# A change to a kernel

A Trainium2 kernel in Tile. Each change is traced through the code before it is run; then its result is given, and at the end why.

## The inputs

The reference program's inputs, by name, type and shape:

~~~text
x: float32 [2, 256, 256]
ctx_1024: float32 [2, 4096, 256]
mask_BxS2_bk0: bool [2, 4096]
mask_BxS2_ik0: int32 [2, 4096]
L0_xattn_Wq: float32 [256, 256]
L0_xattn_bq: float32 [256]
L0_xattn_Wk: float32 [256, 256]
L0_xattn_bk: float32 [256]
L0_xattn_Wv: float32 [256, 256]
L0_xattn_bv: float32 [256]
L0_xattn_Wo: float32 [256, 256]
L0_xattn_bo: float32 [256]
L0_attn_scale1: float32 [256]
L0_attn_scale2: float32 [256]
L0_attn_gamma: float32 [256]
L0_attn_qkv_w: float32 [768, 256]
L0_attn_proj_w: float32 [256, 256]
L0_attn_proj_b: float32 [256]
L0_attn_conv1_w: float32 [512, 256]
L0_attn_conv1_b: float32 [512]
L0_attn_conv2_w: float32 [256, 512]
L0_attn_conv2_b: float32 [256]
L0_ffn_w1_w: float32 [1024, 256]
L0_ffn_w1_s: float32 [1024]
L0_ffn_w2_w: float32 [1024, 256]
L0_ffn_w2_s: float32 [1024]
L0_ffn_h1_w: float32 [1024, 1024]
L0_ffn_h1_s: float32 [1024]
L0_ffn_h2_w: float32 [1024, 1024]
L0_ffn_h2_s: float32 [1024]
L0_ffn_w3_w: float32 [256, 1024]
L0_ffn_w3_s: float32 [256]
L1_xattn_Wq: float32 [256, 256]
L1_xattn_bq: float32 [256]
L1_xattn_Wk: float32 [256, 256]
L1_xattn_bk: float32 [256]
L1_xattn_Wv: float32 [256, 256]
L1_xattn_bv: float32 [256]
L1_attn_Wq: float32 [256, 256]
L1_attn_Wk: float32 [256, 256]
L1_attn_Wv: float32 [256, 256]
L1_attn_gamma: float32 [1]
L1_ffn_gate_w: float32 [8, 256]
L1_ffn_w_gate: float32 [8, 128, 256]
L1_ffn_w_up: float32 [8, 128, 256]
L1_ffn_w_down: float32 [8, 256, 128]
L2_xattn_Wq: float32 [256, 256]
L2_xattn_bq: float32 [256]
L2_xattn_Wk: float32 [256, 256]
L2_xattn_bk: float32 [256]
L2_xattn_Wv: float32 [256, 256]
L2_xattn_bv: float32 [256]
L2_attn_W_k: float32 [256, 256]
L2_attn_W_v: float32 [256, 256]
L2_attn_W_o: float32 [256, 256]
L2_ffn_router_w: float32 [256, 8]
L2_ffn_router_b: float32 [8]
L2_ffn_routed_w1: float32 [8, 256, 128]
L2_ffn_routed_w3: float32 [8, 256, 128]
L2_ffn_routed_w2: float32 [8, 128, 256]
L2_ffn_shared_w1: float32 [2, 256, 128]
L2_ffn_shared_w3: float32 [2, 256, 128]
L2_ffn_shared_w2: float32 [2, 128, 256]
L3_xattn_q_w: float32 [256, 256]
L3_xattn_q_b: float32 [256]
L3_xattn_k_w: float32 [256, 256]
L3_xattn_k_b: float32 [256]
L3_xattn_v_w: float32 [256, 256]
L3_xattn_v_b: float32 [256]
L3_attn_Wq: float32 [256, 256]
L3_attn_Wk: float32 [256, 256]
L3_attn_Wv: float32 [512, 256]
L3_attn_Wg: float32 [512, 256]
L3_attn_Wo: float32 [256, 512]
L3_attn_gnorm_w: float32 [128]
L3_ffn_wq: float32 [256, 256]
L3_ffn_bq: float32 [256]
L3_ffn_wk: float32 [256, 256]
L3_ffn_bk: float32 [256]
L3_ffn_wv: float32 [256, 256]
L3_ffn_bv: float32 [256]
L3_ffn_wo: float32 [256, 256]
L3_ffn_bo: float32 [256]
L3_ffn_ln1_g: float32 [256]
L3_ffn_ln1_b: float32 [256]
L3_ffn_ln2_g: float32 [256]
L3_ffn_ln2_b: float32 [256]
L3_ffn_wr: float32 [256, 8]
L3_ffn_w1: float32 [8, 256, 1024]
L3_ffn_b1: float32 [8, 1024]
L3_ffn_w2: float32 [8, 1024, 256]
L3_ffn_b2: float32 [8, 256]
~~~

## The kernel

This version passes the check below. Parts that the changes do not touch are left out, as marked.

~~~python
from contextlib import ExitStack, contextmanager
import numpy as np
import concourse.bacc as bacc
import concourse.bass as bass
import concourse.tile as tile
from concourse import mybir
from concourse.bass_utils import run_bass_kernel_spmd
F32 = mybir.dt.float32
F32R = mybir.dt.float32r
U8 = mybir.dt.uint8
I32 = mybir.dt.int32
AF = mybir.ActivationFunctionType
ALU = mybir.AluOpType
AX = mybir.AxisListType
PSUM = bass.MemoryType.PSUM
DRAM = bass.MemoryType.DRAM
P = 128
B, S, D, L = 2, 256, 256, 4096
# ... lines 19 to 28 left out
def half_swapped(w):
    return np.roll(w.reshape(4, 2, 32, -1), 1, axis=1).reshape(w.shape)
# ... lines 31 to 167 left out
    slot = np.broadcast_to(p.astype(np.float32), (P, P))
# ... lines 169 to 193 left out
    at, places = 0, {}
# ... lines 195 to 198 left out
COL_AT, NCOL = _places([(n, k) for n, k, _ in COLS])
ROW_AT, NROW = _places([(n, k) for n, k, _ in ROWS])
CONST_AT, NCONST = _places([(n, c.shape[1]) for n, c in _consts()])
def host_arrays(a):
    w = np.zeros((len(SLOTS), P, SLOT), np.float32)
    for i, parts in enumerate(SLOTS):
        at = 0
        for _, r, n, layout in parts:
# ... lines 207 to 213 left out
    return {
# ... lines 215 to 221 left out
        "rows": np.concatenate([a[key].reshape(-1) for _, _, key in ROWS])[None, :],
        "consts": np.ascontiguousarray(np.concatenate([c for _, c in _consts()], axis=1)),
    }
class Pair:
    def __init__(self, h, l, both=None):
        self.h, self.l, self.both = h, l, both
    def __getitem__(self, at):
        return Pair(self.h[at], self.l[at])
    def rearrange(self, *a, **k):
        return Pair(self.h.rearrange(*a, **k), self.l.rearrange(*a, **k))
# ... lines 232 to 234 left out
class Lane:
    def __init__(self, top, name, side):
        self.top, self.name, self.side = top, name, side
        self.tc, self.nc, self.ins = top.tc, top.nc, top.ins
        self.sm = top.ctx.enter_context(self.tc.tile_pool(name=f"{name}sm", bufs=2))
        self.n, self.flip = 0, 0
        self.mm_tags, self.mm_turn = ["mm"], 0
        self.score_tags, self.score_turn = [(self, "mm")], 0
        self.mm_from = None
    def t(self, pool, shape, tag, dt=F32, **k):
        self.n += 1
        return pool.tile(shape, dt, tag=tag, name=f"{self.name}{tag}_{self.n}", **k)
    def t2(self, pool, shape, tag, **k):
        both = self.t(pool, [shape[0], 2] + list(shape[1:]), tag, F32R, **k)
        return Pair(both[:, 0], both[:, 1], both)
    @contextmanager
    def pool(self, name, **k):
        with self.tc.tile_pool(name=f"{self.name}{name}", side=self.side, **k) as pool:
            yield pool
    def mm(self):
        if self.mm_from is not None:
            return self.mm_from()
        self.mm_turn = (self.mm_turn + 1) % len(self.mm_tags)
        return self.t(self.ps, [P, 512], self.mm_tags[self.mm_turn])
    def mm2(self):
        return self.mm().rearrange("p (a n) -> p a n", a=2)
    @staticmethod
    def slot(name):
        return next((i, s) for i, s in enumerate(SLOTS) if s[0][0] == name)
    def weights(self, *names, lo=None):
# ... lines 265 to 267 left out
        used = sum(r * n for _, r, n, _ in parts)
# ... lines 269 to 272 left out
        got, at = [], 0
        for _, r, n, _ in parts:
# ... lines 275 to 278 left out
    def weights_in(self, pool):
        self.wp, own = pool, self.wp
        yield
        self.wp = own
    def weights_plain(self, name, pool):
        i, ((_, r, n, _),) = self.slot(name)
# ... lines 285 to 288 left out
        at = COL_AT[name][0] + i
        return self.top.cols[:, at : at + n]
    def row(self, name, pool, tag=None):
        at, n = ROW_AT[name]
        r = self.t(pool, [P, n], tag or f"row_{name}", bufs=1)
        self.nc.sync.dma_start(r, self.ins["rows"][0:1, at : at + n].to_broadcast([P, n]))
        return r
    def const(self, pool, name):
        at, n = CONST_AT[name]
# ... lines 298 to 320 left out
    def mm3(self, out, a, b, start, stop, tie=lambda inst: None):
        for i, (x, y) in enumerate(((a.h, b.h), (a.h, b.l), (a.l, b.h))):
            tie(self.nc.tensor.matmul(out, lhsT=x, rhs=y, start=start and i == 0, stop=stop and i == 2))
# ... lines 324 to 348 left out
        ps = self.mm2()
# ... lines 350 to 371 left out
        ps = self.mm2()
# ... lines 373 to 377 left out
        ps = self.mm2()
# ... lines 379 to 384 left out
        ps = self.proj_t(w, xT, 0)
# ... lines 386 to 394 left out
    def add_rows(self, x, row, pool, tag="xb"):
        xb = self.t(pool, [P, 2, D], tag, bufs=1)
        self.nc.gpsimd.tensor_tensor(xb, x, self.pair(row), ALU.add)
        return xb
    def dram(self, shape, name):
        return self.t(self.top.dram, shape, name)
    ADD = 3 * HD
    def to_dram(self, pair, dst):
        self.nc.sync.dma_start(dst.rearrange("r m p n -> p r m n"), pair.both.bitcast(F32))
    def rows_from(self, x, at, n, src, step=1):
        to = x[at : at + step * (n - 1) + 1 : step].bitcast(F32)
        self.nc.sync.dma_start(to, src.bitcast(F32) if src.dtype == F32R else src)
    def stack(self, x, src, heads, parts, at=0, step=1):
# ... lines 408 to 414 left out
        for at, k in ones:
# ... lines 416 to 418 left out
    def shift_rows(self, mp, nm, qs, step=1):
        nc, n = self.nc, nm.shape[2]
        both = self.t(self.sm, [P, 2, 2, n], f"sh_both{n}", F32R)
        nc.vector.tensor_copy(both[:, :, 0, :], nm)
        nc.vector.tensor_sub(both[:, :, 1, :], nm, both[:, :, 0, :].bitcast(F32))
        both = both.bitcast(F32)
        def rest(tie=lambda inst: None):
            ps = self.mm()
            for t in range(2):
                tie(nc.tensor.transpose(ps[: 2 * n, t * P : (t + 1) * P], both[:, t, :, :].rearrange("p a j -> p (a j)"), self.top.eye))
# ... lines 429 to 433 left out
    def mh_scores(self, mp, keys, queries, scale, tie=lambda inst: None):
        nc = self.nc
        p = self.t(mp, [P, GRP, S], "p", bufs=self.p_bufs)
        for a in range(0, GRP, 2):
            ps = self.score()
            for j in range(2):
                tie(nc.tensor.matmul(ps[:, j, :], lhsT=keys(a + j), rhs=queries(a + j), start=True, stop=True))
            self.last_exp = nc.scalar.activation(p[:, a : a + 2, :], ps, AF.Exp, scale=scale)
        return p
    def mh_values(self, p, v, acc, start, stop, after=None, tie=lambda inst: None):
        for j in range(GRP):
            inst = self.nc.tensor.matmul(acc[STRIP * j : STRIP * j + v(j).shape[1], :S], lhsT=v(j), rhs=p[:, j, :], start=start, stop=stop)
            tie(inst)
# ... lines 447 to 449 left out
    def score(self):
        self.score_turn = (self.score_turn + 1) % len(self.score_tags)
        lane, tag = self.score_tags[self.score_turn]
        return lane.t(lane.ps, [P, 512], tag).rearrange("p (a n) -> p a n", a=2)
    def mh_finish(self, g, acc, o, full=True):
# ... lines 455 to 462 left out
        def rest(tie=lambda inst: None):
            ps = self.mm()
            for t in range(2):
                tie(nc.tensor.transpose(ps[:, t * P : (t + 1) * P], oT[:, t * P : (t + 1) * P], self.top.eye))
# ... lines 467 to 489 left out
class Perceiver:
    def __init__(self, ctx, tc, ins, out):
        self.ctx, self.tc, self.nc, self.ins, self.out = ctx, tc, tc.nc, ins, out
        pool = lambda name, **k: ctx.enter_context(tc.tile_pool(name=name, **k))
# ... lines 494 to 504 left out
    CK = 256
    def x_queries(self, n, x):
        k, nc = self.a, self.nc
        pre, scale = f"x{n}", (1.0 / 16.0, 1.0, 4.0)[n]
        wq, wk = k.weights(f"{pre}.wq", f"{pre}.wk")
        qkT = self.x.t2(self.xq, [P, 2, S], "qkT", bufs=2)
        qb, fill = (self.x.t(self.x.sm, [P, 2], tag) for tag in ("qb", "fill"))
        with k.pool("xq", bufs=1) as ap:
            xnT = k.transposed(k.layernorm(x, ap), ap, "xnT")
            qf = k.t(ap, [P, 2, S], "qf")
            ps = k.proj_t(wq, xnT, 0)
            for m in range(2):
                nc.scalar.activation(qf[:, m, :], ps[:, m, :], AF.Identity, bias=k.col(f"{pre}.bq", m))
            qT = k.t2(ap, [P, 2, S], "qT")
            k.split(qT, qf)
            k.split(qkT, k.proj_t(wk, qT, 0), scale=scale)
            psb = k.mm()
            for i in range(2):
                for c in range(2):
                    nc.tensor.matmul(psb[:, i : i + 1], lhsT=qf[:, c, i * P : (i + 1) * P], rhs=k.col(f"{pre}.bk", c), start=c == 0, stop=c == 1)
            nc.vector.tensor_scalar(qb, psb[:, :2], scale, None, ALU.mult)
            if n == 0:
                nc.vector.tensor_scalar(fill, qb, -1.0, -1.0e9, ALU.mult, ALU.add)
        return qkT, qb, fill
    def xattn_mean(self, xp, n, b, queries):
# ... lines 530 to 537 left out
        tie = Turns(self.tc).put
        raw, kx, vx, gone, score, exps, turned = {}, {}, {}, {}, {}, {}, {}
        least, most, total, o = ([None, None] for _ in range(4))
# ... lines 541 to 555 left out
        def parts(name, got, u):
            got[u] = []
            for h, r in enumerate(raw.pop((name, u))):
                both = k.t(xp, [P, 2, 2, self.CK], name, F32R, bufs=self.KV_BUFS[name])
                x = Pair(both[:, 0], both[:, 1])
# ... lines 561 to 566 left out
        def scores(i):
# ... lines 568 to 581 left out
            for h in range(n_h):
                for c in range(2):
                    k.mm3(score[i][:, h * self.CK : (h + 1) * self.CK], qkT[:, c, q * P : (q + 1) * P], kx[u][h][:, c, :], c == 0, c == 1, tie)
            if q == 1 and u in prep:
                self.prep(xp, b, u, kx[u], *w3)
        def greatest(i):
            u, q = divmod(i, 2)
            if masked:
                tie(nc.vector.copy_predicated(score[i], gone[u], fill[:, q : q + 1].to_broadcast([P, self.UN])))
            nm = k.t(k.sm, [P, 1], f"nm{q}")
            tie(nc.vector.tensor_reduce(nm, score[i], axis=AX.X, op=ALU.max, negate=True))
            if u:
                tie(nc.vector.tensor_scalar(nm, nm, least[q], None, ALU.min))
            least[q] = nm
        def exponents(i):
            u, q = divmod(i, 2)
            p, su = k.t(xp, [P, self.UN], "p", bufs=2), k.t(k.sm, [P, 1], f"su{q}", bufs=4)
            tie(nc.scalar.activation(p, score.pop(i), AF.Exp, bias=least[q], accum_out=su))
            top, down = k.t(k.sm, [P, 1], f"top{q}"), None
            tie(nc.vector.tensor_scalar(top, least[q], -1.0, qb[:, q : q + 1], ALU.mult, ALU.add))
            if u:
                down = k.t(k.sm, [P, 1], f"down{q}")
                tie(nc.scalar.activation(down, top, AF.Exp, bias=most[q], scale=-1.0))
            most[q], exps[i] = top, (p, su, down)
        def turn(i):
            p, pst = exps[i][0], k.t(k.ps, [P, 512], "mm")
            for t in range(n_t):
                tie(nc.tensor.transpose(pst[:, t * P : (t + 1) * P], p[:, t * P : (t + 1) * P], self.eye))
            turned[i] = k.t2(xp, [P, self.UN], "pT", bufs=2)
            tie(nc.scalar.copy(turned[i].h, pst))
            return lambda: tie(nc.vector.tensor_sub(turned[i].l, pst, turned[i].h))
        def values(i):
            u, q = divmod(i, 2)
            (_, su, down), pT = exps.pop(i), turned.pop(i)
            acc = k.t(k.ps, [P, 512], "mm")[:, :D]
            for t in range(n_t):
                k.mm3(acc, pT[:, t * P : (t + 1) * P], vx[u][t // 2][:, t % 2, :], t == 0, t == n_t - 1, tie)
            if u == 0:
                o[q], total[q] = k.t(xp, [P, D], f"o{q}", bufs=1), su
                tie(nc.vector.tensor_copy(o[q], acc))
            else:
                tie(nc.vector.tensor_scalar(su, total[q], down, su, ALU.mult, ALU.add))
                tie(nc.vector.scalar_tensor_tensor(o[q], o[q], down, acc, ALU.mult, ALU.add))
                total[q] = su
        steps = 2 * n_u
        for i in range(steps + 2):
            rest = lambda: None
            if i < steps:
                scores(i)
            if 1 <= i <= steps:
                rest = turn(i - 1)
            if i < steps:
                greatest(i)
            rest()
            if i < steps:
# ... lines 637 to 639 left out
        ps = k.mm2()
# ... lines 641 to 649 left out
    def xattn(self, xp, n, b, x, queries):
# ... lines 651 to 654 left out
        if n == 0:
            wv, wo = k.weights("x0.wv", "x0.wo")
            xb = k.add_rows(x, k.row("x0.bo", xp, "bias"), xp, "xn")
            oT = k.proj_t_split(wv, oT, xp, "kvk", bias="x0.bv", bufs=2)
            w = wo
        else:
            (w,) = k.weights(f"{pre}.wv")
            xb = k.add_rows(x, k.row(f"{pre}.bv", xp, "bias"), xp, "xn")
        nc.vector.tensor_add(y, k.proj(w, oT), xb)
        return y
    def prep_alone(self, xp, b, units, bufs=None):
# ... lines 666 to 670 left out
        for u in units:
            kx = []
            for h in range(self.UN // self.CK):
                at = b * L + u * self.UN + h * self.CK
                both = k.t(xp, [P, 2, 2, self.CK], "kx", F32R, bufs=bufs or self.KV_BUFS["kx"])
                kx.append(Pair(both[:, 0], both[:, 1]))
# ... lines 677 to 679 left out
            k.mm_tags = ["mm", "mm", "pr"]
            self.prep(xp, b, u, kx, *w3, bufs=1 if bufs else 2)
            k.mm_tags = ["pr"]
    def prep(self, xp, b, u, kx, wk, wv, bufs=2):
        k, nc = self.x, self.nc
        for m in range(2):
            ps = k.mm()
# ... lines 687 to 715 left out
    def l0_attn(self, k, b, x, wp=None):
# ... lines 717 to 722 left out
        with k.pool("a0", bufs=1) as ap:
# ... lines 724 to 728 left out
            xb = k.add_rows(xn, bp, ap)
# ... lines 730 to 736 left out
            for i in range(2):
                ps = k.mm()
# ... lines 739 to 755 left out
            for i in range(2):
                ps = k.mm()
# ... lines 758 to 773 left out
            nc.vector.tensor_add(y, u, xb)
# ... lines 775 to 829 left out
    def tanh_half(self, g, ps, m=None):
# ... lines 831 to 837 left out
    def l1_attn(self, b, x):
        k, nc = self.a, self.nc
        wq, wk = k.weights("a1.wq", "a1.wk")
        (wv,) = k.weights("a1.wv")
        with k.pool("a1", bufs=1) as ap:
            gamma = k.row("a1.gamma", ap)
            xn = k.layernorm(x, ap)
            xnT = k.transposed(xn, ap, "xnT")
            fT = k.proj_t_split(wq, xnT, ap, "fT")
            gT = k.proj_t_split(wk, xnT, ap, "gT")
            h = k.t2(ap, [P, 2, D], "h")
            k.split(h, k.proj(wv, xnT))
            base = k.t(ap, [P, 2, D], "base")
            nc.gpsimd.tensor_tensor(base, x, xn, ALU.add)
            out = self.new_x(b)
            ps = k.proj([fT[:, c, :] for c in range(2)], gT)
            nm = k.t(k.sm, [P, 2], "nm2")
            nc.vector.tensor_reduce(nm, ps, axis=AX.X, op=ALU.max, negate=True)
            p = k.t(ap, [P, 2, S], "p")
            su = k.t(k.sm, [P, 2], "su2")
            for t in range(2):
                nc.scalar.activation(p[:, t, :], ps[:, t, :], AF.Exp, bias=nm[:, t : t + 1], accum_out=su[:, t : t + 1])
            ri = k.t(k.sm, [P, 2], "ri2")
            nc.vector.reciprocal(ri, su)
            pT = k.transposed(p, ap, "pT")
            pso = k.proj([h[:, s, :] for s in range(2)], pT)
            u = k.t(ap, [P, 2, D], "u")
            for t in range(2):
                nc.vector.tensor_scalar(u[:, t, :], pso[:, t, :], ri[:, t : t + 1], gamma, ALU.mult, ALU.mult)
            nc.gpsimd.tensor_tensor(out, u, base, ALU.add)
        return out
    def logits(self, k, xnT, gate, bias=None, out=None):
        w = k.col(gate, 0, 16).rearrange("p (c e) -> p c e", c=2)
        ps = k.mm()[:, :16].rearrange("p (t e) -> p t e", t=2)
# ... lines 872 to 881 left out
    def wide(v):
        return v.unsqueeze(2).to_broadcast([P, v.shape[1], 8])
    def first_max(self, v, tag, hot=None):
        k, nc, nt = self.a, self.nc, v.shape[1]
        mx = k.t(k.sm, [P, nt], f"fm{nt}_{tag}")
        nc.vector.reduce_max(mx, v, axis=AX.X)
        at = k.t(k.sm, [P, nt, 8], f"fm{nt}_at")
        nc.vector.tensor_tensor(at, v, self.wide(mx), ALU.is_equal)
        nc.vector.tensor_mul(at, at, self.first.unsqueeze(1).to_broadcast([P, nt, 8]))
        most = k.t(k.sm, [P, nt], f"fm{nt}_most")
        nc.vector.reduce_max(most, at, axis=AX.X)
        if hot is None:
            hot = k.t(k.sm, [P, nt, 8], f"fm{nt}_hot_{tag}")
        nc.vector.tensor_tensor(hot, at, self.wide(most), ALU.is_equal)
# ... lines 896 to 901 left out
    def along(self, fp, g):
        k, nc = self.a, self.nc
        ps = k.mm()
# ... lines 905 to 923 left out
            nc.vector.scalar_tensor_tensor(u, psu, 0.5, g, ALU.mult, ALU.mult)
        else:
            nc.gpsimd.tensor_tensor(g, g, gate, ALU.mult)
            nc.vector.tensor_mul(u, psu, g)
        k.split(h, u)
    def experts_weights(self, g, u, d):
        k = self.a
        wg, wu = [None, None], [None, None]
        for i in range(2):
            (wg[i],) = k.weights(f"{g}.{i}")
            (wu[i],) = k.weights(f"{u}.{i}")
        return wg, wu, lambda: k.weights(f"{d}.0")[0] + k.weights(f"{d}.1")[0]
    def l1_ffn(self, b, x):
        k, nc = self.a, self.nc
        wg, wu, wd = self.experts_weights("f1.wg", "f1.wu", "f1.wd")
        with k.pool("f1", bufs=2) as fp:
            xn = k.layernorm(x, fp)
            xf = k.t(fp, [P, 2, S], "xf", bufs=1)
            k.copy(xf, k.transpose2(xn, 0))
            top, hot = self.first_max(self.logits(k, xf, "f1.gate"), "a")
            gates = self.along(fp, hot)
            rw = k.t(k.sm, [P, 2], "rw")
            nc.scalar.activation(rw, top, AF.Tanh, scale=0.5)
            nc.vector.tensor_scalar(rw, rw, 0.5, 0.5, ALU.mult, ALU.add)
            xs = k.t(fp, [P, 2, D], "xs", bufs=1)
            for i in range(2):
                nc.vector.tensor_scalar(xs[:, i, :], xn[:, i, :], rw[:, i : i + 1], None, ALU.mult)
            xsT = k.transposed(xs, fp, "xsT")
            h = k.t2(fp, [P, 8, S], "h", bufs=1)
            for e in range(0, 8, 2):
                self.glu(fp, h[:, e : e + 2, :], wg[e // 4], wu[e // 4], xsT, e % 4, gates[:, e : e + 2, :])
# ... lines 955 to 962 stand in the diff
            xnT = k.transposed(k.layernorm(x, ap), ap, "xnT")
            sel = k.const(ap, "sq").rearrange("p (m h) -> p m h", m=2)
            diag = k.const(ap, "diag")
            k.mh_tiles(ap)
            ks = [k.stack_tile(ap, f"k{i}", S, [(k.ADD, 2)]) for i in range(2)]
            qs = [k.stack_tile(ap, f"q{i}", S, [(k.ADD + 2, 2)]) for i in range(2)]
            qT = k.t2(ap, [P, 2, S], "qT")
            sq = k.t(ap, [P, 2, S], "o")
            ps = k.proj_t(wk, xnT, 0)
            nc.scalar.activation(sq, ps, AF.Square)
            k.split(qT, ps)
            q_d = k.dram([2, 2, P, S], f"a2q{b}")
            k.to_dram(qT, q_d)
            ps = k.mm()
            for m in range(2):
                nc.tensor.matmul(ps[:HEADS, :S], lhsT=sel[:, m, :], rhs=sq[:, m, :], start=m == 0, stop=m == 1)
            sqs = k.t2(ap, [HEADS, S], "sqs")
            k.split(sqs, ps[:HEADS, :S])
            sqd = k.dram([2, HEADS, S], f"a2s{b}")
            for i, part in enumerate((sqs.h, sqs.l)):
                nc.sync.dma_start(sqd[i], part.bitcast(F32))
            v = k.t(ap, [P, 2, HEADS, STRIP], "v")
            nc.gpsimd.memset(v, 0.0)
            nc.gpsimd.memset(v[:, :, :, HD], 1.0)
            k.copy(v[:, :, :, :HD], k.proj(wk, xnT).rearrange("p t (h d) -> p t h d", d=HD))
            bd = k.t(ap, [P, 2, P], "bd")
            ps = k.mm2()
            for c in range(2):
                for d in range(2):
                    k.mm3(ps[:, c, :], wk[d][:, c * P : (c + 1) * P], wv[d], d == 0, d == 1)
            for c in range(2):
# ... lines 994 to 997 left out
            for g in range(4):
                k4, q4 = ks[g % 2], qs[g % 2]
                g4 = slice(GRP * g, GRP * g + GRP)
                k.stack(k4, q_d, g4, k.KEYS)
                k.stack(q4, q_d, g4, k.QUERIES)
                k.rows_from(q4, k.ADD, 2, sqd[:, g4, :])
                k.rows_from(k4, k.ADD + 2, 2, sqd[:, g4, :])
                acc = k.mm()
                ps = [k.mh_scores(ap, lambda j: k4[:, j, t * P : (t + 1) * P], lambda j: q4[:, j, :], 0.5) for t in range(2)]
# ... lines 1007 to 1018 left out
    def l2_ffn(self, b, x):
        k, nc = self.a, self.nc
        s1, s3 = k.weights("f2.s1", "f2.s3")
        (s2,) = k.weights("f2.s2")
        w1, w3, w2 = self.experts_weights("f2.w1", "f2.w3", "f2.w2")
        with k.pool("f2", bufs=2) as fp:
            br = k.row("f2.br", fp)
            xf = k.t(fp, [P, 2, S], "xf", bufs=1)
            xnT = k.transposed(k.layernorm(x, fp), fp, "xnT", plain=xf)
            lg = self.logits(k, xf, "f2.gate", bias=br)
            v1, hot1 = self.first_max(lg, "a")
            v2, hot2 = self.first_max(self.without(lg, hot1), "b")
            d = k.t(k.sm, [P, 2], "gd")
            nc.vector.tensor_sub(d, v2, v1)
            nc.scalar.activation(d, d, AF.Exp)
            g1 = k.t(k.sm, [P, 2], "g1")
            nc.vector.tensor_scalar(g1, d, 1.0, None, ALU.add)
            nc.vector.reciprocal(g1, g1)
            g2 = k.t(k.sm, [P, 2], "g2")
            nc.vector.tensor_mul(g2, d, g1)
            g8 = k.t(k.sm, [P, 2, 8], "g8")
            nc.vector.tensor_mul(g8, hot1, self.wide(g1))
            h2 = k.t(k.sm, [P, 2, 8], "gh")
            nc.vector.tensor_mul(h2, hot2, self.wide(g2))
            nc.vector.tensor_add(g8, g8, h2)
            gates = self.along(fp, g8)
            h = k.t2(fp, [P, 10, S], "h", bufs=1)
            self.glu(fp, h[:, 0:2, :], s1, s3, xnT, 0)
            for e in range(0, 8, 2):
                self.glu(fp, h[:, 2 + e : 4 + e, :], w1[e // 4], w3[e // 4], xnT, e % 4, gates[:, e : e + 2, :])
            out = self.new_x(b)
            nc.vector.tensor_add(out, k.proj([s2[0], s2[1]] + w2(), h), x)
        return out
    N_C = L // 1024
    HALF = 64
    PARTS = 4
    MASK, SHIFT = 3, 7
# ... lines 1056 to 1065 stand in the diff
        def tile(tag, n):
            return k.t(self.early if at < self.N_C else self.late, [P, GRP, n], tag, F32R, bufs=1)
        if c == 0 and i < self.Q_SETS:
            x = tile(f"q{i}", S)
            nc.gpsimd.tensor_copy(x, self.unmask.unsqueeze(1).to_broadcast([P, GRP, S]))
            self.x3_q.append(x)
        if at < self.RING:
            x = tile(f"k{at}", 512)
            nc.gpsimd.memset(x.bitcast(F32), 1.0)
            self.x3_k.append(x)
        return self.x3_q[i % self.Q_SETS], self.x3_k[at % self.RING]
    def gone_keys(self):
        k, nc = self.a, self.nc
        d = k.t(self.dram, [B, L], "gone_d", U8)
        g = k.t(self.fix, [B * L // P, P], "gone", U8)
        nc.sync.dma_start(g, self.ins["keep"].rearrange("b (k p) -> (b k) p", p=P))
        nc.vector.tensor_scalar(g, g, 0.0, None, ALU.is_equal)
        nc.sync.dma_start(d.rearrange("b (k p) -> (b k) p", p=P), g)
        return d
    def masks(self):
        k, nc = self.a, self.nc
        with k.pool("mask", bufs=1) as mp:
            mi = k.t(mp, [B * L // P, P], "mi", I32)
            nc.sync.dma_start(mi, self.ins["drop"].rearrange("b (k p) -> (b k) p", p=P))
            mf = k.t(mp, [B * L // P, P], "mf")
            nc.vector.tensor_scalar(mf, mi, 0.0, -BIG, ALU.is_gt, ALU.mult)
            nc.sync.dma_start(self.md.rearrange("b (k p) -> (b k) p", p=P), mf)
            for b in range(B):
                src = self.md[b : b + 1, :].rearrange("a (u n) -> (a u) n", n=512).unsqueeze(1).to_broadcast([L // 512, GRP, 512])
                nc.sync.dma_start(self.mk_d[b], src)
            fill = k.t(mp, [4, 2048], "fill")
            nc.gpsimd.memset(fill, 1.0)
            nc.sync.dma_start(self.fill_d, fill)
    def x3_queries(self, b, x):
        k = self.a
        (wq,) = k.weights("x3.wq")
        with k.pool("x3q", bufs=1) as ap:
            xnT = k.transposed(k.layernorm(x, ap), ap, "xnT")
            k.to_dram(k.proj_t_split(wq, xnT, ap, "qT", bias="x3.bq"), self.q_d[b])
    def l3_xattn(self, xs):
        k, nc = self.x, self.nc
        n_c = self.N_C
        n = B * GRP * n_c
        state, out, full, later = {}, {}, [], []
        tie, step, steps = lambda inst: None, 1, iter(())
        def place(at):
# ... lines 1112 to 1118 stand in the diff
            if c == 0:
                for h in range(2):
                    at = h * self.HALF
                    for r, part in enumerate(k.QUERIES):
                        src = self.q_d[b, part].rearrange("m (h d) n -> d (m h) n", d=HD)
                        k.rows_from(q4, at + r, HD, src[:, g4, :], self.PARTS)
                    if i >= self.Q_SETS:
                        k.rows_from(q4, at + self.SHIFT, 2, self.zeros, self.PARTS)
                state[i] = q4, k.t(self.early, [P, 2, GRP, 2 * n_c], "pm", bufs=2), []
            q4, pm, ks = state[i]
            u2 = slice(2 * c, 2 * c + 2)
            for r, src in ((0, self.kh_d), (1, self.kh_d), (2, self.kl_d)):
                nc.sync.dma_start(k4[r :: self.PARTS].bitcast(F32), src[b, u2, :, g4, :].rearrange("u d j n -> (u d) j n"))
            nc.sync.dma_start(k4[self.MASK :: self.HALF].bitcast(F32), self.mk_d[b, u2])
# ... lines 1133 to 1152 stand in the diff
                nc.vector.tensor_reduce(nm, pm, axis=AX.X, op=ALU.max, negate=True)
                rest = k.shift_rows(self.early, nm, [(q4, h * self.HALF + self.SHIFT) for h in range(2)], self.PARTS)
                later.append([self.LATER, lambda: rest(tie)])
            yield
        def exponents(at, s, values):
            _, _, c, i = place(at)
            q4, _, ks = state[i]
            p = k.t(xp, [P, 2, GRP, S], "p", bufs=k.p_bufs)
            for a in range(0, GRP, 2):
                advance()
                ps = [k.score() for _ in range(2)]
                for j in range(2):
                    for h in range(2):
                        rows = slice(h * self.HALF, (h + 1) * self.HALF)
                        tie(nc.tensor.matmul(ps[h][:, j, :], lhsT=ks[c][rows, a + j, s * P : (s + 1) * P], rhs=q4[rows, a + j, :], start=True, stop=True))
                exps = [nc.scalar.activation(p[:, h, a : a + 2, :], ps[h], AF.Exp, scale=0.25) for h in range(2)]
                if values:
                    finish(*values.pop(0))
            return [(p[:, h], at, s, h, exps[h]) for h in range(2)]
        def finish(p, at, s, h, after):
            b, g, c, i = place(at)
            if s + h == 0:
                v = k.t(xp, [P, 2, 4, GRP, HD + 1], "v", bufs=3)
                nc.sync.dma_start(v.rearrange("p u k j r -> p (u k j r)"), self.v_d[b, g, :, 2 * c : 2 * c + 2].rearrange("p u n -> p (u n)"))
                state["v"] = v
            v, end = state["v"], c == n_c - 1 and s == 3 and h == 1
            k.mh_values(p, lambda j: v[:, h, s, j, :], acc, c + s + h == 0, end, after, tie)
            if end:
                if g == 0:
                    out[b] = self.new_x(b)
                rest = k.mh_finish(g, acc, out[b])
                later.append([self.LATER, lambda: finished(rest, b, g)])
        def finished(rest, b, g):
            rest(tie)
            at = slice(64 * g, 64 * g + 64)
            o = out[b][:, :, at]
            nc.gpsimd.tensor_tensor(o, o, xs[b][:, :, at], ALU.add)
            nc.gpsimd.tensor_tensor(o, o, k.pair(bv[:, at]), ALU.add)
            if g == GRP - 1:
                full.append((b, out[b]))
        def advance(n=1):
            for _ in range(n):
                next(steps, None)
                for x in later[:]:
                    x[0] -= 1
                    if not x[0]:
                        later.remove(x)
                        x[1]()
# ... lines 1201 to 1230 stand in the diff
                if full:
                    yield full.pop()
            advance(self.STEPS - 8)
        for x in last:
# ... lines 1235 to 1246 stand in the diff
            self.tc.add_manual_dep(inst.ins, self.tied.ins.name, order, reason="in turn")
        self.tied = inst
    @staticmethod
    def a3_weights(k):
        w = k.weights("a3.wq", "a3.wqs") + k.weights("a3.wk", "a3.wks")
        return w + k.weights("a3.wv") + k.weights("a3.wg")
    def l3_attn(self, k, b, x, w=None):
        nc = self.nc
        wq, wqs, wk, wks, wv, wg, *wo = w or self.a3_weights(k)
        with k.pool("a3", bufs=1) as ap:
            xnT = k.transposed(k.layernorm(x, ap), ap, "xnT")
            cos, sin = k.const(ap, "cos"), k.const(ap, "sin")
            decay = k.const(ap, "decay").rearrange("p (t h n) -> p t h n", t=2, h=4)
            gn = k.row("a3.gn", ap)
            rot = []
            for i, (w, s) in enumerate(((wq, wqs), (wk, wks))):
                r = k.t(ap, [P, 2, S], f"rot{i}")
                u = k.t(ap, [P, 2, S], "u")
                nc.vector.tensor_mul(u, k.proj_t(w, xnT, 0), k.pair(cos))
                v = k.t(ap, [P, 2, S], "w")
                nc.vector.tensor_mul(v, k.proj_t(s, xnT, 0), k.pair(sin))
                nc.gpsimd.tensor_tensor(r, u, v, ALU.add)
                rot.append(r)
            qT, kT = rot
            v = k.t(ap, [P, 2, 512], "v")
            gg = k.t(ap, [P, 2, 512], "gg")
            for i in range(2):
                for w, dst in ((wv, v), (wg, gg)):
                    ps = k.mm()
                    for c in range(2):
                        k.mm3(ps, xnT[:, c, i * P : (i + 1) * P], w[c], c == 0, c == 1)
# ... lines 1278 to 1296 left out
            for t in range(2):
                ps = k.mm().rearrange("p (h n) -> p h n", h=4)
# ... lines 1299 to 1304 left out
                nc.vector.reduce_sum(ss, sq, axis=AX.X)
# ... lines 1306 to 1329 left out
        for at in (2, 9, 10, 17, 19):
# ... lines 1331 to 1349 left out
    def l3_ffn_attn(self, k, b, x, w, rows, tiles, picks, out):
        nc = self.nc
        wq, wk, wv, wo = w
        with k.pool("f3a", bufs=1) as ap:
            xn, hn = k.layernorm(x, ap, second=("hn", 1 + 1e-5, 1e-10))
            qs, ks, v = tiles
            bv, bo, g2, c2 = rows
# ... lines 1357 to 1364 left out
            def products(at, rows, left, right):
                both = k.t(k.ps, [P, 1024], "f").rearrange("p (h a n) -> p h a n", h=2, a=2)
                for a in range(2):
                    for h in range(2):
                        r = slice(h * self.HALF, h * self.HALF + rows)
                        nc.tensor.matmul(both[:, h, a, :], lhsT=left(r, at + a), rhs=right(r, at + a), start=True, stop=True)
                return both
            for at in range(0, HEADS // 2, 4):
                nm = k.t(k.sm, [P, 2, 2, 4], "sh_nm8")
                for t in range(2):
                    for a in range(0, 4, 2):
                        both = products(at + a, k.ADD, lambda r, j: qs[r, j, t * P : (t + 1) * P], lambda r, j: ks[r, j, :])
                        nc.vector.tensor_reduce(nm[:, t, :, a : a + 2], both, axis=AX.X, op=ALU.max, negate=True)
# ... lines 1378 to 1380 left out
                ps = k.mm()
# ... lines 1382 to 1387 left out
            for g in range(HEADS // GRP):
                acc, ps = k.mm(), []
                for t in range(2):
                    both = products(2 * g, k.ADD + 2, lambda r, j: ks[r, j, t * P : (t + 1) * P], lambda r, j: qs[r, j, :])
                    p = k.t(ap, [P, 2, 2, S], "p", bufs=k.p_bufs)
                    nc.scalar.activation(p.rearrange("p a h n -> p h a n"), both, AF.Exp, scale=0.25)
# ... lines 1394 to 1397 left out
            xb = k.add_rows(xn, bo, ap, "hn")
            oT = k.transposed(o, ap, "hT")
            y = k.t(ap, [P, 2, D], "hTs")
            nc.vector.tensor_add(y, k.proj(wo, oT), xb)
# ... lines 1402 to 1412 left out
    def route(self, lg, tri, ones, pool):
# ... lines 1414 to 1416 left out
        mx, _ = self.first_max(lg, "a", m[:, :, 0, :])
        self.first_max(self.without(lg, m[:, :, 0, :]), "b", m[:, :, 1, :])
        mf = k.t(pool, [P, 8], "r_mf")
        nc.vector.reduce_sum(mf, m[:, :, 0, :].rearrange("p t e -> p e t"), axis=AX.X)
        n = k.mm()[:, : NT * 16].rearrange("p (t i e) -> p t i e", t=NT, i=2)
# ... lines 1422 to 1431 left out
        pr = sm("r_pr", 8)
        nc.vector.tensor_sub(pr, lg, self.wide(mx))
        nc.scalar.activation(pr, pr, AF.Exp)
        su = sm("r_su")
        nc.vector.reduce_sum(su, pr, axis=AX.X)
        nc.vector.reciprocal(su, su)
        nc.vector.tensor_mul(pr, pr, self.wide(su))
        pk = sm("r_pk", 2, 8)
        nc.vector.tensor_mul(pk, kept, pr.unsqueeze(2).to_broadcast([P, NT, 2, 8]))
        w = sm("r_w", 2)
        nc.vector.reduce_sum(w, pk, axis=AX.X)
        den = sm("r_den")
        nc.vector.reduce_sum(den, w, axis=AX.X)
# ... lines 1445 to 1452 left out
    def moe(self, h2, lg, out, base, consts, pool):
        k, nc, cap = self.a, self.nc, P
        tri, ones, slot = consts
# ... lines 1456 to 1459 left out
        ps = [[k.mm() for _ in range(2)] for _ in range(2)]
# ... lines 1461 to 1479 left out
        acc = [k.t(k.ps, [P, 512], "acc").rearrange("p (t d) -> p t d", t=2) for _ in range(2)]
        for e in range(8):
# ... lines 1482 to 1484 left out
            for half in range(2):
                ps = k.mm().rearrange("p (f s) -> p f s", f=4)
# ... lines 1487 to 1494 left out
            psg = k.mm()
# ... lines 1496 to 1500 left out
            ps = k.mm()
# ... lines 1502 to 1514 left out
            nc.sync.dma_start(self.out.rearrange("(t p) d -> p t d", p=P)[:, at, :], out[:, at, :])
    PREP = {(1, 0): range(6, 8), (1, 1): range(4, 8), (2, 1): range(0, 4)}
    ALONE = {}
    FIRST, BEFORE, BEHIND = (0, 2), (2, 4), (4, 6)
    KV_BUFS = {"kx": 4, "vx": 4, "raw": 6}
    POOL = {"kx": (0, 1), "vx": (1, 1)}
    @contextmanager
    def psum(self, lane, **tags):
        with self.tc.tile_pool(name=f"{lane.name}ps{lane.n}", bufs=1, space=PSUM, side=lane.side) as pool:
            lane.ps = PoolTags(pool, tags)
            yield
    def run(self):
        nc, a, x = self.nc, self.a, self.x
        self.eye = a.const(self.fix, "eye")
        xb = [self.new_x(b) for b in range(B)]
        for b in range(B):
            nc.sync.dma_start(xb[b], self.ins["x"][b * S : (b + 1) * S, :].rearrange("(t p) d -> p t d", p=P))
        self.cols = a.t(self.fix, [P, NCOL], "cols")
        nc.sync.dma_start(self.cols, self.ins["cols"])
        self.first = a.const(self.fix, "first")
        self.unmask = a.const(self.fix, "unmask").to_broadcast([P, S])
        self.mhalf = a.t(self.fix, [P, 4], "mhalf")
        nc.gpsimd.memset(self.mhalf, -0.5)
        self.w1h, self.w12 = a.t(self.fix, [P, 8], "w1h"), a.t(self.fix, [P, 8], "w12")
        nc.vector.tensor_scalar(self.w1h, a.col("f0.w1", 0, 8), 0.5, None, ALU.mult)
        nc.vector.tensor_mul(self.w12, self.w1h, a.col("f0.w2", 0, 8))
        self.q_d = a.dram([B, 2, 2, P, S], "q_d")
        self.gone_d = self.gone_keys()
        self.kh_d = a.dram([B, L // 512, HD, HEADS, 512], "kh_d")
        self.kl_d = a.dram([B, L // 512, HD, HEADS, 512], "kl_d")
        self.mk_d = a.dram([B, L // 512, GRP, 512], "mk_d")
# ... lines 1546 to 1559 stand in the diff
            a.wraw = wa.enter_context(a.pool("wraw", bufs=2))
            a.wp = wa.enter_context(a.pool("w", bufs=4))
            with ExitStack() as early:
                x.mm_tags = ["pr"]
                self.x3_q, self.x3_k = [], []
                l3 = self.l3_xattn(xb)
                with self.psum(x, mm=2, s=2, pr=1), self.psum(a, mm=3), x.pool("wraw", bufs=1) as x.wraw, x.pool("w", bufs=2) as wp, x.pool("xq", bufs=1) as self.xq:
                    x.wp = wp
                    with x.pool("x", bufs=1) as xp:
                        xq = {0: self.x_queries(0, xb[0])}
                        self.prep_alone(xp, 0, range(*self.FIRST))
                        xb[0] = self.xattn(xp, 0, 0, xb[0], xq[0])
                        xq[1] = self.x_queries(0, xb[1])
                        xb[0] = self.l0_attn(a, 0, xb[0])
                        xb[1] = self.xattn(xp, 0, 1, xb[1], xq[1])
                    with x.pool("x0", bufs=1) as xp, a.pool("f0", bufs=2) as fp:
                        self.prep_alone(xp, 0, range(*self.BEFORE), 2)
                        with x.pool("w0", bufs=2) as w0:
                            x.mm_tags = ["s"]
                            xb[1] = self.l0_attn(x, 1, xb[1], w0)
                        x.mm_tags = ["pr"]
                        xb[0] = self.l0_ffn(0, xb[0], fp)
                        xq[0] = self.x_queries(1, xb[0])
                        self.prep_alone(xp, 0, range(*self.BEHIND), 2)
                    with x.pool("x", bufs=1) as xp:
                        with a.pool("f0", bufs=2) as fp:
                            xb[1] = self.l0_ffn(1, xb[1], fp)
                        xq[1] = self.x_queries(1, xb[1])
                        xb[0] = self.xattn(xp, 1, 0, xb[0], xq[0])
# ... lines 1589 to 1603 stand in the diff
                        if y is None:
                            af(2, b)
                        else:
                            xb[b] = y
            x.mm_from = None
            fp = self.ctx.enter_context(x.pool("f3", bufs=1))
            base, h2 = x.t(fp, [P, NT, D], "base"), x.t2(fp, [P, NT, D], "h2")
            lg = x.t(fp, [P, NT, 8], "lg")
            consts = x.const(fp, "tri"), x.t(fp, [P, P], "ones"), x.const(fp, "slot")
            nc.gpsimd.memset(consts[1], 1.0)
            with self.psum(a, mm=2, f=1), self.psum(x, mm=2, f=1), x.pool("w", bufs=1) as x.wp:
                rows = [a.row(f"f3.{r}", x.wp) for r in ("bv", "bo", "g2", "c2")]
                picks = self.picks(a, x.wp), a.const(x.wp, "extra")
                x.mm_tags, x.score_tags, x.wraw, x.p_bufs = ["mm"], [(x, "mm")], a.wraw, 2
                w = self.a3_weights(a) + x.weights("a3.wo")
                lanes = a, x
                for b, k in enumerate(lanes):
                    xb[b] = self.l3_attn(k, b, xb[b], w)
                w = a.weights("f3.wq", "f3.wk") + a.weights("f3.wv", "f3.wo")
                for b, k in enumerate(lanes):
                    with k.pool("f3t", bufs=1) as tp:
                        at = slice(2 * b, 2 * b + 2)
                        self.l3_ffn_attn(k, b, xb[b], w, rows, self.f3_tiles(k, tp), picks, (base[:, at, :], h2[:, at, :], lg[:, at, :]))
        with self.psum(a, mm=6, acc=2), a.pool("wraw", bufs=4) as a.wraw, a.pool("w", bufs=7) as a.wp, a.pool("f3m", bufs=1) as pool:
            self.moe(h2, lg, a.t(pool, [P, NT, D], "out"), base, consts, pool)
class PoolTags:
    def __init__(self, pool, bufs):
        self.pool, self.bufs = pool, bufs
    def tile(self, shape, dt, tag, name):
        return self.pool.tile(shape, dt, tag=tag, name=name, bufs=self.bufs[tag])
def kernel(**inputs):
# ... lines 1635 to 1642 left out
~~~

## The check

Each version is built for the chip and then run in the instruction-level simulator with its race detector on. The run must end, and the outputs must be finite and agree with the reference within bounds. A version can fail by a data race, a semaphore race, a deadlock, NaN or inf, wrong values, a read of memory that it has not written, or a refusal by the build. The simulator fills memory that was never written with NaN and refuses most reads of bytes that still belong to an earlier tile. Tile gives a tile its slot at its first write; tiles of one tag take their slots in the order in which the code first writes them, while other ready work may be reordered; a deadlock over slots is found when the kernel is built. The race detector takes semaphore waits and drains, with what follows from them, as order. Queue order serves between TensorE's matmuls and transposes, except in the row-tile case below; on another engine it does not order a compute instruction's write after an earlier compute instruction's read, whatever the distance. It also counts as data races, when nothing orders them, two engines on one PSUM bank and 32-partition quadrant, reads included; two matmuls from different row tiles of one tiling mode into one bank and quadrant; and two Pool instructions in which different Q7 cores both read or both write the same 16 partitions, the cores being counted from each operand's start partition. A wait on an engine's compute instruction covers its earlier compute instructions. Most reads of SBUF or PSUM bytes last written under another tensor's name are refused, padding included.

## Change 1, to the kernel above

~~~diff
--- before.py
+++ after.py
@@ -955,8 +955,8 @@
             out = self.new_x(b)
             nc.vector.tensor_add(out, k.proj(wd(), h), x)
         return out
-    def l2_attn(self, b, x):
-        k, nc = self.a, self.nc
+    def l2_attn(self, k, b, x):
+        nc = self.nc
         wk, wv = k.weights("a2.wk", "a2.wv")
         (wo,) = k.weights("a2.wo")
         with k.pool("a2", bufs=1) as ap:
@@ -1056,10 +1056,9 @@
     RING = 7
     Q_SETS = 3
     LEAD = 1
-    WIDE = 4
+    BOTH = 1
     STEPS = 9
     LATER = 4
-    EARLY = 3
     def x3_tiles(self, at):
         k, nc = self.x, self.nc
         i, c = divmod(at, self.N_C)
@@ -1112,7 +1111,7 @@
             i, c = divmod(at, n_c)
             b, g = divmod(i, GRP)
             return b, g, c, i
-        def max_steps(at, early=False):
+        def max_steps(at):
             b, g, c, i = place(at)
             g4 = slice(GRP * g, GRP * g + GRP)
             q4, k4 = self.x3_tiles(at)
@@ -1133,20 +1132,12 @@
             ks.append(k4)
             for j in range(GRP):
                 for t in range(2):
-                    if early:
-                        ps = [self.a.mm() for _ in range(2)]
-                    else:
-                        both = self.x3_find()
-                        ps = [both[:, :512], both[:, 512:]]
+                    both = self.x3_find()
                     for h in range(2):
                         rows = slice(h * self.HALF, (h + 1) * self.HALF)
-                        tie(nc.tensor.matmul(ps[h], lhsT=q4[rows, j, t * P : (t + 1) * P], rhs=k4[rows, j, :], start=True, stop=True))
+                        tie(nc.tensor.matmul(both[:, h * 512 : (h + 1) * 512], lhsT=q4[rows, j, t * P : (t + 1) * P], rhs=k4[rows, j, :], start=True, stop=True))
                     at = pm[:, t, j, 2 * c : 2 * c + 2]
-                    if early:
-                        for h in range(2):
-                            nc.vector.reduce_max(at[:, h : h + 1], ps[h], axis=AX.X)
-                    else:
-                        nc.vector.tensor_reduce(at, both.rearrange("p (h n) -> p h n", h=2), axis=AX.X, op=ALU.max)
+                    nc.vector.tensor_reduce(at, both.rearrange("p (h n) -> p h n", h=2), axis=AX.X, op=ALU.max)
                     yield
             if c == n_c - 1:
                 nm = k.t(k.sm, [P, 2, GRP], "sh_nm")
@@ -1201,30 +1192,24 @@
         ahead = n_c + self.LEAD
         self.zeros = k.t(self.early, [2 * GRP, S], "zeros", F32R, bufs=1)
         nc.gpsimd.memset(self.zeros.bitcast(F32), 0.0)
-        for at in range(self.EARLY):
-            steps = max_steps(at, early=True)
-            advance(self.STEPS)
-        yield None
         xp = self.late
         self.x3_banks(k)
         bv = k.row("x3.bv", xp)
         k.mh_tiles(xp)
         acc = k.t(self.a.ps, [P, 512], "acc")
         nc.vector.memset(acc, 0.0)
-        for at in range(self.EARLY, n_c):
+        yield 1, None
+        for at in range(ahead):
             steps = max_steps(at)
             advance(self.STEPS)
-        advance(self.LATER)
-        yield 1, None
-        for at in range(n_c, ahead):
-            steps = max_steps(at)
-            advance(self.STEPS)
+            if at == n_c - 1:
+                advance(self.LATER)
         last = []
         self.tied = None
         tie = self.tie
         for at in range(n):
-            if at == self.WIDE:
-                self.x3_banks(k, wide=True)
+            if at == self.BOTH:
+                k.score_tags += 2 * [(self.a, "mm")]
             steps = max_steps(at + ahead) if at + ahead < n else iter(())
             for s in range(4):
                 last = exponents(at, s, last)
@@ -1235,12 +1220,11 @@
             finish(*x)
         advance(self.LATER)
         yield full.pop()
-    def x3_banks(self, k, wide=False):
-        self.x3_psum.close()
-        self.x3_psum.enter_context(self.psum(k, f=2, s=1) if wide else self.psum(k, f=1, s=3))
+    def x3_banks(self, k):
+        self.x3_psum.enter_context(self.psum(k, f=2, s=1))
         self.x3_find = lambda: k.t(k.ps, [P, 1024], "f")
         k.mm_from = lambda: self.x3_find()[:, :512]
-        k.score_tags = [(k, "s")] + 2 * [(self.a if wide else k, "mm" if wide else "s")]
+        k.score_tags = [(k, "s")]
     def tie(self, inst):
         if self.tied is not None:
             order = mybir.DependencyInfo(mybir.DependencyClass.NoSync, mybir.DependencyReason.DATA)
@@ -1546,14 +1530,13 @@
         self.v_d = a.dram([B, 4, P, L // 512, 4 * GRP * (HD + 1)], "v_d")
         self.md = a.dram([B, L], "md")
         self.fill_d = a.dram([4, 2048], "fill_d")
-        blocks = (), (self.l1_attn, self.l1_ffn), (self.l2_attn, self.l2_ffn)
         def af(n, b):
-            for stage in blocks[n]:
-                xb[b] = stage(b, xb[b])
-            if n == 2:
+            if n == 1:
+                xb[b] = self.l1_ffn(b, self.l1_attn(b, xb[b]))
+                xq[b] = self.x_queries(2, xb[b])
+            else:
+                xb[b] = self.l2_ffn(b, xb[b])
                 self.x3_queries(b, xb[b])
-            else:
-                xq[b] = self.x_queries(n + 1, xb[b])
         a.p_bufs = 2
         x.p_bufs, x.score_tags = 4, [(x, "s")]
         with ExitStack() as wa:
@@ -1589,15 +1572,18 @@
                         for n in range(1, 3):
                             if n == 1:
                                 self.masks()
+                            else:
+                                xb[0] = self.l2_attn(a, 0, xb[0])
                             af(n, 0)
                             if n == 2:
                                 self.early = early.enter_context(a.pool("x3e", bufs=2))
-                                next(l3)
                             xb[1] = self.xattn(xp, n, 1, xb[1], xq[1])
                             self.prep_alone(xp, *self.ALONE.get((n, 1), (0, ())))
                             if n < 2:
                                 af(n, 1)
                                 xb[0] = self.xattn(xp, n + 1, 0, xb[0], xq[0])
+                    x.mm_tags = ["mm", "mm", "pr"]
+                    xb[1] = self.l2_attn(x, 1, xb[1])
                 x.p_bufs = 3
                 with ExitStack() as self.x3_psum, self.psum(a, mm=2, acc=1), x.pool("x3", bufs=2) as self.late:
                     for b, y in l3:
~~~

### Trace

1. The diff in order.
- `l2_attn` takes its lane `k` as an argument instead of always using `self.a`.
- The constants `WIDE = 4` and `EARLY = 3` go, and `BOTH = 1` arrives.
- `max_steps` loses its `early` arm. Every find tile now comes from `self.x3_find()`, a [P, 1024] PSUM tile of tag `f`.
- In `l3_xattn` the early loop and `yield None` go. `yield 1, None` moves in front of all steps, and one loop `for at in range(ahead)` follows.
- At `at == self.BOTH` the list `k.score_tags` gains two `(self.a, "mm")` entries.
- `x3_banks` opens `f=2, s=1` once and sets `k.score_tags = [(k, "s")]`.
- `af` is split: n == 1 runs the l1 blocks and `x_queries`; n == 2 runs `l2_ffn` and `x3_queries`.
- `run` calls `l2_attn(a, 0, ...)` before `af(2, 0)`, drops `next(l3)`, and calls `l2_attn(x, 1, ...)` under `x.mm_tags = ["mm", "mm", "pr"]`.

2. `l2_attn` on lane x. The call is indented past the close of `x.pool("x")` but still inside `self.psum(x, mm=2, s=2, pr=1)` and `x.pool("w", bufs=2)`. It loads `wk, wv` as one group and `wo` as another, so two weight tiles meet two slots. `k.mh_scores` uses `x.score_tags = [(x, "s")]` with two banks. It takes one `ps` per pair of heads, writes both halves, then runs one Exp, so each tile retires without needing the next. `p` uses `x.p_bufs = 4`. `acc = k.mm()` and the transposes of `mh_finish` rotate over tags mm, mm, pr, all three of which exist in `PoolTags`. Several interior lines are left out; nothing printed goes wrong here.

3. Do the readers of `xb[1]` and `q_d` still follow their writers? `xattn(xp, 2, 1, ...)` sets `xb[1]`, then `l2_attn(x, 1, xb[1])` replaces it. The first item of `l3` is `(1, None)`, so `af(2, 1)` runs `l2_ffn` and `x3_queries(1, ...)`, which writes `q_d[1]`. The branch `af(2, 0)` wrote `q_d[0]` earlier. `max_steps(0)` now starts after both, and reads only b = 0 until at = 16. This closes.

4. Is anything in the early pool touched before it opens? `self.early` is entered after `af(2, 0)`. The generator body first runs in `for b, y in l3`, later than that, so `self.zeros` has its pool. `x3_tiles(at)` takes k0 to k3 from `early` and later ones from `late`, which is open too. This closes.

5. PSUM bank count. During l3, lane a holds `mm=2, acc=1`, which is 3 banks. Lane x holds `f=2` of 1024 fp32 each, 4096 bytes or two 2 KiB banks, so 4 banks, plus `s=1`. The total is 3 + 4 + 1 = 8, the eight banks the Trainium skill gives in its PSUM page. It fits.

6. The find matmuls. Each writes `both[:, h * 512 : (h + 1) * 512]`, exactly one bank per h. The two row halves, partitions 0–63 and 64–127, are different row tiles but write different banks. The reduce reads both afterwards as [P, 2, 512]. This closes.

7. The step counts. `max_steps` yields 4 × 2 = 8 times and once more at the end, nine in all, matching `STEPS = 9`. For at = 3 the ninth step appends `[4, ...]`, which the same advance lowers to 3; `advance(self.LATER)` then brings it to 0 on its third trip. The rest of `shift_rows` is therefore issued before at = 4. `ahead` is 4 + 1 = 5, so k tiles 0 to 4 are in hand, under `RING = 7`. This closes.

8. The score tiles on the first trip, at = 0. `x3_banks` left `k.score_tags = [(k, "s")]`, and the extension is guarded by `if at == self.BOTH:` with `BOTH = 1`, so it has not happened. `exponents(0, 0, [])` runs `ps = [k.score() for _ in range(2)]`. With one entry, `score_turn` is `(0 or more + 1) % 1 = 0` both times. Hence `ps[0]` and `ps[1]` both have tag `s` of lane x, and `PoolTags` gives that tag `bufs = 1`.

9. Can these two tiles share one slot in turn? The writes run in the order j=0,h=0; j=0,h=1; j=1,h=0; j=1,h=1, each through `tie(nc.tensor.matmul(ps[h][:, j, :], ...))`. The first takes the only slot for `ps[0]`. The second is the first write of `ps[1]` and needs that slot. The slot comes free only after every accessor of `ps[0]`: the matmul j=1,h=0 and the Exp `nc.scalar.activation(p[:, h, a : a + 2, :], ps[h], ...)` with h = 0.

10. Could the scheduler move j=1,h=0 ahead of j=0,h=1? `tie = self.tie` is set before the loop, and the nested functions see the rebound name. `tie` records `add_manual_dep(inst.ins, self.tied.ins.name, ...)`, so j=1,h=0 depends on j=0,h=1. The circle is: j=0,h=1 waits for the release of `ps[0]`, the release waits for j=1,h=0, and that waits for j=0,h=1. Nothing printed breaks it, and no data or timing enters.

11. Do later trips matter? From at = 1 the list is s, mm, mm; consecutive pairs are drawn from one s bank and two mm banks, so any pair has two distinct slots, for example (mm, mm) or (mm, s). Only at = 0 meets the circle, with s = 0 and a = 0 already enough. In the version before the change, the same trip had `s=3` for lane x.

12. Weighing. The hand-over of `xb`, `q_d`, the early pool, the banks and the step counts close. SBUF totals cannot be formed from the printed lines. The fault in steps 8 to 10 is certain on every schedule: two score tiles held together on one slot, with the matmul order fixed by manual dependencies. The forecast is a slot deadlock, found when the kernel is built, before any run.

Verdict before the run: it deadlocks (chance of passing: 3 in 100).

### Result

The version deadlocked.

~~~text
DeadlockException: Deadlock detected!
Tile xv_1758_12472 (needed by I-12473, InstDMACopy from kernel.py::1167) is waiting for a slot of tag 'v' of pool 'xx3' (bufs=3); all of that tag's slots are held by xv_1690_12035, xv_1716_12175, xv_1734_12313.
Tile xs_1682_12003 (needed by I-12005, InstMatmult from kernel.py::1158) is waiting for a slot of tag 's' of pool 'xps1620' (bufs=1); all of that tag's slots are held by xs_1681_12002.
Tile awr_1145_16983 (needed by I-16984, InstDMACopy from kernel.py::270) is waiting for a slot of tag 'wr' of pool 'awraw' (bufs=2); all of that tag's slots are held by awr_1143_16978, xwr_2294_16505.
Tile aw_1144_16980 (needed by I-16981, InstTensorCopy from kernel.py::316) is waiting for a slot of tag 'w' of pool 'aw' (bufs=4); all of that tag's slots are held by aw_1087_16487, aw_1089_16492, aw_1091_16497, aw_1093_16502.
If the tiles on a line above must be live at the same time, raise bufs= for their tag or give some of them another tag.
  line 1625, in kernel: with tile.TileContext(nc, schedule_with_timeline_sim=True) as tc, ExitStack() as ctx:
~~~

## Trying a fix

Steps 8 to 10 found this fault: xs_1682_12003 at line 1158 waits for tag 's', bufs=1, held by xs_1681_12002. A repair must supply two distinct slots at trip 0; with all eight banks taken, lane a's mm tiles must join then, so BOTH becomes 0.

~~~diff
--- before.py
+++ after.py
@@ -1057,5 +1057,5 @@
     Q_SETS = 3
     LEAD = 1
-    BOTH = 1
+    BOTH = 0
     STEPS = 9
     LATER = 4
~~~

At trip 0 the list is s, mm, mm before the first score is drawn, so the pairs run (mm, mm), (s, mm), (mm, s), always on distinct slots. The bank count stays 8. The scores now queue behind the mm tiles of `l2_ffn` for b = 1, which need nothing from them, so no circle arises. The other waits in the message look like consequences. A race or space fault hidden behind the deadlock remains possible. Chance of passing: 87 in 100.

The patched version passed the check.

The run confirms that three slots from trip 0 end the wait; nothing was run on a chip. The patch cures the fault for the check. It gives up the delay of one trip that change 1 wanted: the scores of trip 0 now share lane a's `mm` slots with `l2_ffn` for b = 1. "must supply two distinct slots" and "must join then" are too strong: with the `h` loop outside the `j` loop, `ps[0]` could be finished before `ps[1]` is first written. That order was not run.

## Why change 1 failed

The deciding rule is that a slot stays held until every accessor of its tile is done, so an accessor may not be ordered behind the first write of another tile that waits for the same slot. It comes from Tile's slot handling; the slot counts and the enforced order come from the code. Before the change, `x3_banks` listed three score entries from the start, in the narrow form and in the wide one.

On a chip. The build stops while the instructions are being ordered, so no program exists and nothing reaches a chip.

The trace in hindsight. Steps 8 to 10 decided it. Step 2 rested partly on left-out lines of `l2_attn`. The patched version keeps that call, the bank total of step 5 and the nine steps of step 7, so under the check those doubts close, and so does the question of SBUF totals that step 12 left open. Step 11's claim about later trips is borne out, since the patched version uses the list s, mm, mm from at = 0.

To carry over. When a change moves the point at which extra tags join a rotation, count the slots behind the list on the trips before that point, against the tiles the loop holds at once under its enforced order.
